# A change to a kernel

A Trainium2 kernel in raw Bass. Each change is traced through the code before it is run; then its result is given, and at the end why.

## The inputs

The reference program's inputs, by name, type and shape:

~~~text
x: float32 [8, 256, 128]
ctx_1024: float32 [8, 256, 128]
pos_BxS2: int32 [8, 256]
mask_Bx1xSxS2_ik1: int32 [8, 1, 256, 256]
mask_Bx1x1xS2_ff1: float32 [8, 1, 1, 256]
L0_attn_head_dim_mask: int32 [128]
L0_attn_w_q: float32 [128, 128]
L0_attn_w_k: float32 [128, 128]
L0_attn_w_v: float32 [128, 128]
L0_attn_w_o: float32 [128, 128]
L0_xattn_wq: float32 [128, 128]
L0_xattn_wk: float32 [128, 128]
L0_xattn_wv: float32 [128, 128]
L0_xattn_wo: float32 [128, 128]
L0_xattn_bq: float32 [128]
L0_xattn_bk: float32 [128]
L0_xattn_bv: float32 [128]
L0_xattn_bo: float32 [128]
L0_ffn_Wg: float32 [128, 8]
L0_ffn_W1: float32 [8, 128, 512]
L0_ffn_b1: float32 [8, 512]
L0_ffn_W2: float32 [8, 512, 128]
L0_ffn_b2: float32 [8, 128]
L1_attn_w_aq: float32 [128, 8, 128]
L1_attn_w_ak: float32 [128, 8, 128]
L1_attn_w_av: float32 [128, 8, 128]
L1_attn_w_ao: float32 [8, 128, 128]
L1_xattn_W_Q: float32 [128, 128]
L1_xattn_b_Q: float32 [128]
L1_xattn_W_K: float32 [128, 128]
L1_xattn_b_K: float32 [128]
L1_xattn_W_V: float32 [128, 128]
L1_xattn_b_V: float32 [128]
L1_xattn_W_O: float32 [128, 128]
L1_xattn_b_O: float32 [128]
L1_ffn_w_gate: int32 [384, 128]
L1_ffn_w_up: int32 [384, 128]
L1_ffn_w_down: int32 [128, 384]
L2_attn_W_in: float32 [128, 32]
L2_attn_b_in: float32 [32]
L2_attn_W_dt1: float32 [128, 64]
L2_attn_b_dt1: float32 [64]
L2_attn_W_dt2: float32 [64, 128]
L2_attn_b_dt2: float32 [128]
L2_attn_A: float32 [1, 1, 128, 16]
L2_attn_D: float32 [128]
L2_xattn_w_q: float32 [128, 128]
L2_xattn_b_q: float32 [128]
L2_xattn_w_k: float32 [128, 128]
L2_xattn_b_k: float32 [128]
L2_xattn_w_v: float32 [128, 128]
L2_xattn_b_v: float32 [128]
L2_xattn_w_o: float32 [128, 128]
L2_xattn_b_o: float32 [128]
L2_ffn_q_w: float32 [128, 128]
L2_ffn_q_b: float32 [128]
L2_ffn_k_w: float32 [128, 64]
L2_ffn_k_b: float32 [64]
L2_ffn_v_w: float32 [128, 64]
L2_ffn_v_b: float32 [64]
L2_ffn_o_w: float32 [128, 128]
L2_ffn_o_b: float32 [128]
L2_ffn_router_w: float32 [128, 8]
L2_ffn_router_b: float32 [8]
L2_ffn_w1: float32 [8, 128, 256]
L2_ffn_b1: float32 [8, 256]
L2_ffn_w2: float32 [8, 256, 128]
L2_ffn_b2: float32 [8, 128]
L3_attn_q_w: float32 [128, 128]
L3_attn_q_b: float32 [128]
L3_attn_k_w: float32 [128, 128]
L3_attn_k_b: float32 [128]
L3_attn_v_w: float32 [128, 128]
L3_attn_v_b: float32 [128]
L3_attn_out_w: float32 [128, 128]
L3_attn_out_b: float32 [128]
L3_attn_rel_emb: float32 [32, 16]
L3_attn_grep_w: float32 [8, 8]
L3_attn_grep_b: float32 [8]
L3_attn_grep_a: float32 [1, 16, 1, 1]
L3_xattn_Wq: float32 [128, 128]
L3_xattn_bq: float32 [128]
L3_xattn_Wk: float32 [128, 128]
L3_xattn_bk: float32 [128]
L3_xattn_Wv: float32 [128, 128]
L3_xattn_bv: float32 [128]
L3_xattn_Wo: float32 [128, 128]
L3_xattn_bo: float32 [128]
L3_ffn_w_gate: float32 [512, 128]
L3_ffn_w_up: float32 [512, 128]
L3_ffn_w_down: float32 [128, 512]
~~~

## The kernel

This version passes the check below. Parts that the changes do not touch are left out, as marked.

~~~python
from contextlib import ExitStack
import concourse.bass as bass
from concourse import mybir
F32 = mybir.dt.float32
BF16 = mybir.dt.bfloat16
F32R = mybir.dt.float32r
I32 = mybir.dt.int32
U32 = mybir.dt.uint32
ALU = mybir.AluOpType
ACT = mybir.ActivationFunctionType
AX = mybir.AxisListType
P = 128
B = 8
S = 256
D = 128
NT = B * S // P
BIG = 1.0e30
E = 8
CAPACITY = 256
# ... lines 20 to 28 left out
        self.bias, self.rope, self.causal, self.clip, self.keymask = bias, rope, causal, clip, keymask
# ... lines 30 to 142 left out
def weight_places():
# ... lines 144 to 149 left out
    place = {"const": 0}
# ... lines 151 to 155 left out
class Line:
    def __init__(self, eng, sem):
        self.eng, self.sem, self.n = eng, sem, 0
    def did(self, ins):
        ins.then_inc(self.sem, 1)
        self.n += 1
    def wait(self):
        self.eng.wait_ge(self.sem, self.n)
    def step(self, ins):
        self.did(ins)
        self.wait()
PAIRS = 8
# ... lines 168 to 209 left out
        each.update(xT_psum=1, xT=1)
    if n[-1] != "r":
        each.update(var=1, rstd=1)
# ... lines 213 to 219 left out
def due(g, offset, per=PAIRS):
    b, rest = divmod(g - offset, per)
# ... lines 222 to 236 left out
def decoder(nc, wpack, x_in, ctx_in, mask_in, kmask_in, pos_in, hdm_in, wint_in, out):
    ctx = ExitStack()
    with ctx:
# ... lines 240 to 242 left out
        def sem(name):
            if name not in sems:
                sems[name] = ctx.enter_context(nc.semaphore(name))
            return sems[name]
        W = sb("W", [P, WIDTH])
        x_tok = sb("x_tok", [P, NT, D])
# ... lines 249 to 251 left out
        QT = sb("QT", [P, 8, S])
# ... lines 253 to 272 left out
        onesb = sb("onesb", [P, P], BF16)
        onesf = sb("onesf", [P, P])
        tri = sb("tri", [P, P], BF16)
# ... lines 276 to 278 left out
        big = sb("big", [P, 8192])
# ... lines 280 to 296 left out
        slot_of = sb("slot_of", [P, 2, NT], I32)
        combT = sb("combT", [E, S])
        rt = sb("rt", [P, 6, NT, E])
        rts = sb("rts", [P, 6, NT])
        ohb = sb("ohb", [P, 2, NT, E], BF16)
# ... lines 302 to 310 left out
        PS = ctx.enter_context(nc.psum_tensor("PS", [P, 8, 512], F32))
# ... lines 312 to 315 left out
        x_done = sem("x_done")
        w_in = (sem("w_in_even"), sem("w_in_odd"), sem("w_in_const"))
        def loaded(g):
            if g == "const":
                return w_in[2], 16
            k = STAGES.index(g)
            return w_in[k % 2], 16 * sum(s in SPAN for s in STAGES[k % 2:k + 1:2])
        x_loaded, ctx_loaded, small_loaded = sem("x_loaded"), sem("ctx_loaded"), sem("small_loaded")
        consts, dve_consts = sem("consts"), sem("dve_consts")
# ... lines 325 to 331 left out
        def w(name, a=0, b=None, rows=P):
            at, n, g = COLS[name]
            at += PLACE[g] - SPAN[g][0]
            b = n if b is None else b
            return W[0:rows, at + a:at + b]
        ident = w("ident")
        mask_row = W[64:65, PLACE["const"] + COLS["mask_row"][0]:PLACE["const"] + COLS["mask_row"][0] + P]
        def tile2(i, b=None):
# ... lines 340 to 345 stand in the diff
            if what in ("decay", "gain"):
                at = 1024 * (t % 4 + (4 if what == "gain" else 0))
                return big[:, at:at + 1024]
            return (QT if what == "x" else V)[:, :, :].rearrange("p a b -> p (a b)")[:, 1024 * (t % 2):1024 * (t % 2) + 1024]
        def ffn_xT(b):
            return QT[:, 6 + b % 2, :]
# ... lines 352 to 363 left out
        def row_scales(b):
            return rt[:, 0, b, 0:2], rt[:, 1, b, 0:2], rt[:, 2, b, 0:2]
# ... lines 366 to 395 left out
        fetched = big[:, 4096:8192].rearrange("p (k t d) -> p k t d", k=2, t=NT)
# ... lines 397 to 408 left out
        def place(m):
# ... lines 410 to 427 left out
        def _(sp):
            sp.dma_start(x_tok[:, :, :], x_in).then_inc(x_loaded, 16)
            def load(g):
                if g in SPAN:
                    a, b = SPAN[g]
                    sp.dma_start(W[:, PLACE[g]:PLACE[g] + b - a], wpack[:, a:b]).then_inc(loaded(g)[0], 16)
# ... lines 434 to 441 left out
            for k, s in enumerate(STAGES):
                if k + 1 < len(STAGES):
                    sp.wait_ge(x_done, base[s])
# ... lines 445 to 448 left out
                if s == "L0f":
                    by_slot = x_slots.rearrange("(c p) d -> p c d", p=P)
                    sp.wait_ge(sem("L0f_scattered"), 16 * 2 * NT)
                    for k, (a, b) in enumerate(((0, 4), (4, 16))):
                        sp.dma_start(big[:, a * P:b * P].rearrange("p (c d) -> p c d", d=D), by_slot[:, a:b, :])\
                          .then_inc(sem(f"L0f_in{k}"), 16)
                    for e in range(E):
                        sp.wait_ge(sem("L0f_copied"), y_copied(e))
                        sp.dma_start(y_slots[CAPACITY * e:CAPACITY * (e + 1), :].rearrange("(j p) d -> p j d", p=P),
# ... lines 458 to 464 left out
            sp.wait_ge(x_done, last_x - 2)
            sp.dma_start(out[:, 0:12, :], x_tok[:, 0:12, :]).then_inc(out_sent, 16)
            sp.wait_ge(x_done, last_x)
            sp.dma_start(out[:, 12:16, :], x_tok[:, 12:16, :]).then_inc(out_sent, 16)
            sp.wait_ge(out_sent, 32)
        @block.gpsimd
        def _(pool):
# ... lines 472 to 481 stand in the diff
                nc.gpsimd.memset(causalT[:, :], 0.0).then_inc(consts, 1)
                pool.wait_ge(consts, EARLY + 3)
                nc.gpsimd.affine_select(out=SEL[:, :, :], in_=SEL[:, :, :], compare_op=ALU.not_equal, fill=1.0,
                                        base=0, pattern=[[-1, 16], [0, P]], channel_multiplier=1).then_inc(consts, 1)
                pool.wait_ge(consts, EARLY + 4)
                nc.gpsimd.affine_select(out=causal[:, :, :], in_=causal[:, :, :], compare_op=ALU.is_ge, fill=-BIG,
                                        base=0, pattern=[[128, 2], [-1, S]], channel_multiplier=1).then_inc(consts, 1)
                pool.wait_ge(consts, EARLY + 5)
                nc.gpsimd.affine_select(out=causalT[:, :], in_=causalT[:, :], compare_op=ALU.is_ge, fill=-BIG,
                                        base=0, pattern=[[1, P]], channel_multiplier=-1).then_inc(consts, 1)
# ... lines 492 to 494 left out
            def turned_stage(a):
# ... lines 496 to 498 left out
                def skip(i):
                    pool.wait_ge(sem("t_xb"), at("t_xb", i - 1)) if i >= 2 else None
                    if a.pool_tail and i >= 2:
                        pool.wait_ge(x_done, base[n] + i - 1)
                    elif a.tail and i >= 2:
                        pool.wait_ge(sem("t_y_read"), at("t_y_read", i - 1))
                    pool.wait_ge(*x_ready(n, i))
# ... lines 506 to 509 left out
                def residual(b):
                    pool.wait_ge(sem("t_y_read"), at("t_y_read", b + 1))
                    pool.wait_ge(sem("t_xb"), at("t_xb", b + 1))
                    if b:
                        pool.wait_ge(x_done, base[n] + b)
                    nc.gpsimd.tensor_tensor(res[:, :, :], resb[:, :, :], XB[:, b % 2, :, :], ALU.add).then_inc(sem("t_sum"), 1)
                def normalise(b):
# ... lines 517 to 520 left out
                    ins.then_inc(x_done, 1)
# ... lines 522 to 528 left out
                pool.wait_ge(*loaded(n))
# ... lines 530 to 564 left out
            def wide_stage(a):
# ... lines 566 to 574 left out
                def rotate(u):
                    pool.wait_ge(sem("w_swap"), at("w_swap", u + 1))
                    nc.gpsimd.tensor_tensor(RTW[:, u % 4, 1, :], QT[:, u % 4, :], w(f"{n}_sink"), ALU.mult).then_inc(sem("w_turned_k"), 1)
# ... lines 578 to 581 left out
                pool.wait_ge(*loaded(n))
# ... lines 583 to 589 left out
            def L2a():
# ... lines 591 to 596 left out
                def root(b):
                    pool.wait_ge(sem("var"), before(n, "var") + b + 1)
                    if b:
                        pool.wait_ge(x_done, base[n] + b)
# ... lines 601 to 608 left out
            def twice(i):
                if i >= 2:
                    pool.wait_ge(sem("L2f_first"), i - 1)
                pool.wait_ge(*x_ready("L2f", i))
                nc.gpsimd.tensor_scalar(XB[:, i % 2, :, :], x_tok[:, 2 * i:2 * i + 2, :], 2.0, None, ALU.mult)\
# ... lines 614 to 620 left out
            def L0f():
                n = "L0f"
                def fetch(i):
                    if i >= 3:
                        pool.wait_ge(sem(f"{n}_combined"), i - 2)
                    for t in (2 * i, 2 * i + 1):
                        for k in range(2):
                            nc.gpsimd.indirect_dma_start(fetched[:, k, t, :], None, y_slots,
# ... lines 629 to 638 stand in the diff
                pool.wait_ge(sem(f"{n}_stored"), 16 * E)
                for i in range(B + 2):
                    if i < B:
                        fetch(i)
                    if i >= 2:
                        inverse_root(n, i - 2)
            def L1f():
                n = "L1f"
                for b in range(B):
                    inverse_root(n, b)
                    pool.wait_ge(sem("rstd"), before(n, "rstd") + b + 1)
                    for j in range(2):
                        ins = nc.gpsimd.tensor_scalar(x_tok[:, 2 * b + j, :], res[:, j, :], mv[:, j, 0:1], rstd[:, j:j + 1],
                                                      ALU.subtract, ALU.mult)
                    ins.then_inc(x_done, 1)
            def L3a():
                n = "L3a"
                pool.wait_ge(*loaded(n))
                pool.wait_ge(x_done, base[n])
                nc.gpsimd.tensor_tensor(On[:, :, :].rearrange("p a (b d) -> p (a b) d", b=8), x_tok[:, :, :],
                                        w(f"{n}_bo").unsqueeze(1).broadcast_to([P, NT, D]), ALU.add).then_inc(sem(f"{n}_xb"), 1)
# ... lines 660 to 670 left out
            def L3f():
                n = "L3f"
                def subtract(b):
# ... lines 674 to 679 left out
                def normalise(b):
# ... lines 681 to 685 left out
                    ins.then_inc(x_done, 1)
# ... lines 687 to 710 left out
        def _(pe):
            pe.wait_ge(*loaded("const"))
            pe.wait_ge(dve_consts, 1)
            def wide_stage(a):
# ... lines 715 to 717 left out
                def fold():
                    pe.wait_ge(*loaded(n))
# ... lines 720 to 727 left out
                def turn_x(b):
                    pe.wait_ge(*x_ready(n, b))
                    if b == 0:
                        if a.causal:
                            pe.wait_ge(consts, CONSTS)
# ... lines 733 to 822 left out
            def turned_stage(a):
# ... lines 824 to 842 left out
                def turn_x(b):
                    if b == 0:
                        pe.wait_ge(*loaded(n))
                        pe.wait_ge(ctx_loaded, 16)
                        y_taken()
                    pe.wait_ge(*x_ready(n, b))
# ... lines 849 to 856 left out
                def spread_angles(b):
                    if b == 0:
                        pe.wait_ge(*loaded(n))
# ... lines 860 to 965 left out
                def scores(gm, ge):
# ... lines 967 to 975 left out
                    if e and ge >= LATE_PAIRS:
                        pe.wait_ge(sem("t_max"), at("t_max", PAIRS * B))
# ... lines 978 to 1022 left out
                def values(T):
                    b, t = T // 4, T % 4
                    pe.wait_ge(sem("t_probs"), at("t_probs", (4 if a.clip else 2) * (T + 1)))
# ... lines 1026 to 1042 left out
                def turn_outputs(b, part):
                    if part == 0:
                        pe.wait_ge(sem("t_outputs"), at("t_outputs", 4 // G * (b + 1)))
                        pe.wait_ge(sem("t_stack"), at("t_stack", min(4 * (b + 2) + (1 if a.clip else 3), 4 * B)))
# ... lines 1047 to 1079 left out
                for g in range(first_step(a), last_step(a)):
# ... lines 1081 to 1085 left out
                    def outputs_of(part):
                        if (b := due(g, a.out_at + part - a.clip)) is not None:
# ... lines 1088 to 1103 left out
                    if a.clip:
                        outputs_of(1)
                        turns_of_outputs()
                        units_of()
                        if (b := due(g, X_AT)) is not None:
                            turn_x(b)
                        if (b := due(g, CAP_AT)) is not None:
# ... lines 1111 to 1116 stand in the diff
                            turn_shift((g - 3) // 2)
                        units_of()
                        outputs_of(0)
                    else:
                        outputs_of(1)
                        turns_of_outputs()
# ... lines 1123 to 1128 left out
                    if not a.clip:
                        if g < 0:
                            stream_on(MAXB[0], 4 * (g % 2))
                        elif n == "L3x" and g == 0:
                            pe.wait_ge(sem("L3f_wsum"), 1)
                            nc.tensor.matmul(PS[:, OUTB, 0:3], onesf[:, :], rts[:, 4, 0:3], start=True, stop=True)\
                              .then_inc(sem("L3f_wmean_psum"), 1)
                        elif g < PAIRS:
                            if n == "L3x":
                                pe.wait_ge(sem("L3f_wmean"), 1)
                            if n != "L3x" or g >= 3:
                                stream_on(OUTB, 4)
                        elif g >= PAIRS * B:
# ... lines 1142 to 1171 stand in the diff
                        pe.wait_ge(sem(f"{n}_copied"), x_copied(e - 2))
                    for j in range(2):
                        mm = nc.tensor.transpose(PS[:, (2, 6)[e % 2], j * P:(j + 1) * P], slot_x(e)[:, j, :], ident)
                    mm.then_inc(sem(f"{n}_xe_psum"), 1)
                def first_layer(e):
                    pe.wait_ge(sem(f"{n}_copied"), x_copied(e))
# ... lines 1178 to 1183 left out
                def second_layer(e):
# ... lines 1185 to 1188 left out
                    for j in range(2):
                        for c in range(4):
                            nc.tensor.matmul(PS[:, bank, j * P:(j + 1) * P], QT[:, hidden(e, c), j * P:(j + 1) * P],
# ... lines 1192 to 1195 left out
                pe.wait_ge(consts, CONSTS)
# ... lines 1197 to 1205 left out
            def L2f():
# ... lines 1207 to 1212 left out
                mm.then_inc(sem(f"{n}_lg_psum"), 1)
# ... lines 1214 to 1255 left out
            def scan_turn_x(b):
                pe.wait_ge(*x_ready("L2a", b))
                if b == 0:
                    pe.wait_ge(*loaded("L2a"))
# ... lines 1260 to 1276 left out
            def L1f():
                n = "L1f"
                GATE, UP, XTB = 0, 2, 4
                def turn(b):
                    pe.wait_ge(x_done, base[n] - B + b + 1)
# ... lines 1282 to 1379 left out
            def L3a():
# ... lines 1381 to 1440 left out
                pe.wait_ge(*loaded(n))
                pe.wait_ge(x_done, base[n])
# ... lines 1443 to 1520 left out
        def _(act):
# ... lines 1522 to 1525 left out
            def wide_stage(a):
# ... lines 1527 to 1529 left out
                def scale_output():
                    act.wait_ge(*loaded(n))
# ... lines 1532 to 1542 left out
                def copy_x(b):
                    act.wait_ge(sem("t_xT_psum"), at("t_xT_psum", b + 1))
                    nc.scalar.copy(OT[:, b, :], PS[:, XVB, 0:S]).then_inc(sem("t_xT"), 1)
# ... lines 1546 to 1575 left out
                def copy_pt(u):
# ... lines 1577 to 1580 left out
                    nc.scalar.copy(PTW[:, u % 4, 0:cols], PS[:, PTB[u % 2], 0:cols]).then_inc(sem("w_pt"), 1)
# ... lines 1582 to 1597 left out
            def turned_stage(a):
# ... lines 1599 to 1609 left out
                def outputs(T):
# ... lines 1611 to 1616 left out
                    nc.scalar.copy(OT[:, 4 + 2 * (b % 2) + t // a.shared, :], PS[:, OUTB, 0:S]).then_inc(sem("t_outputs"), 1)
# ... lines 1618 to 1627 left out
                def copy_cap(b):
                    act.wait_ge(sem("t_cap_psum"), at("t_cap_psum", b + 1))
                    if b >= 2:
                        act.wait_ge(sem("t_clipped"), at("t_clipped", PAIRS * (b - 1)))
                    nc.scalar.copy(capT[:, b % 2, :], PS[:, SHB, :]).then_inc(sem("t_capT"), 1)
                def copy_x(b):
# ... lines 1634 to 1640 left out
                    nc.scalar.copy(xT[:, :], PS[:, SHB, 0:S]).then_inc(sem("t_xT"), 1)
                def copy_rot(b):
# ... lines 1643 to 1645 left out
                    nc.scalar.copy(ROT, PS[:, SHB, :]).then_inc(sem("t_rot"), 1)
                def high(b, k):
                    x, t0 = "qk"[k % 2], 2 * (k // 2)
                    if b >= 2:
                        act.wait_ge(sem("t_turned"), at("t_turned", PAIRS * (b - 2) + 4 * (k // 2 + 1)))
# ... lines 1651 to 1657 left out
                def copy_on(b):
# ... lines 1659 to 1661 left out
                    nc.scalar.copy(xs[0:rows, :, :].rearrange("p j c -> p (j c)"), PS[0:rows, SHB, 0:S]).then_inc(sem("t_oT"), 1)
                def copy_y(b):
# ... lines 1664 to 1666 left out
                    nc.scalar.copy(resb[:, :, :].rearrange("p j c -> p (j c)"), PS[:, SHB, 0:S]).then_inc(sem("t_y_read"), 1)
# ... lines 1668 to 1671 left out
                act.wait_ge(*loaded(n))
                act.wait_ge(sem("t_ready"), TURNED.index(n) + 1)
                for g in range(first_step(a), last_step(a)):
# ... lines 1675 to 1679 left out
                    else:
# ... lines 1681 to 1683 left out
                        if 0 <= g - a.lag < PAIRS * B:
# ... lines 1685 to 1691 left out
                    if a.clip:
                        for u in range(4):
                            if (b := due(g, a.unit_at[u] + 1)) is not None:
                                high(b, u)
                    if (b := due(g, a.ot_at)) is not None:
                        copy_on(b)
                    if not a.tail and (b := due(g, a.y_at)) is not None:
                        add_bias(b)
                    if a.pool_tail and (b := due(g, a.y_at)) is not None:
# ... lines 1701 to 1712 stand in the diff
                    act.wait_ge(sem(f"{n}_h_psum"), e + 1)
                    if e >= 2:
                        act.wait_ge(sem(f"{n}_ye"), e - 1)
                    for c in range(4):
                        ins = nc.scalar.activation(QT[:, hidden(e, c), :],
                                                   PS[:, (GA, GB)[e % 2] + c // 2, (c % 2) * S:(c % 2 + 1) * S],
                                                   ACT.Gelu_apprx_tanh, bias=w(f"{n}_b1", 4 * e + c, 4 * e + c + 1))
                    ins.then_inc(sem(f"{n}_h"), 1)
            def L2f():
                n = "L2f"
                turned_stage(ATTNS[n])
                def gelu(k):
# ... lines 1725 to 1728 left out
                    for c in range(2):
                        ins = nc.scalar.activation(QT[:, 2 * (k % 4) + c, :], PS[:, k % 4, c * S:(c + 1) * S], ACT.Gelu,
                                                   bias=w(f"{n}_b1", 2 * e + c, 2 * e + c + 1))
                    ins.then_inc(sem(f"{n}_h"), 1)
                act.wait_ge(sem("logits_shifted"), {"L0f": 1, "L2f": 2}[n])
                nc.scalar.activation(rt[:, 1, :, :], rt[:, 0, :, :], ACT.Exp).then_inc(sem("logits_exp"), 1)
                for k in range(B * E):
                    gelu(k)
                    if k % E == 4:
# ... lines 1738 to 1740 left out
                        nc.scalar.copy(combT[:, :], PS[0:E, 7, 0:S]).then_inc(sem(f"{n}_combT"), 1)
            def scan_turned_x(b):
# ... lines 1743 to 1745 left out
                nc.scalar.copy(xN(b), PS[:, 7, 0:S]).then_inc(sem("L2a_x"), 1)
            def scan_projected(b):
# ... lines 1748 to 1750 left out
                else:
                    act.wait_ge(*loaded("L2a"))
# ... lines 1753 to 1764 left out
            def L1f():
                n = "L1f"
                for b in range(B):
# ... lines 1768 to 1770 left out
                    nc.scalar.activation(QT[:, 0:3, :], halves_of(0), ACT.Silu).then_inc(sem(f"{n}_silu"), 1)
# ... lines 1772 to 1777 left out
            def L2a():
# ... lines 1779 to 1790 left out
                def scaled(t):
# ... lines 1792 to 1802 left out
                act.wait_ge(*loaded(n))
# ... lines 1804 to 1818 left out
            def L3a():
                n = "L3a"
                act.wait_ge(*loaded(n))
                def copy_x(c):
                    act.wait_ge(sem(f"{n}_front_psum"), c + 1)
                    nc.scalar.copy(QT[:, 2 * c:2 * c + 2, :].rearrange("p a b -> p (a b)"), PS[:, c, :]).then_inc(sem(f"{n}_front"), 1)
# ... lines 1825 to 1849 left out
                for g in range(4):
                    act.wait_ge(sem(f"{n}_shift"), g + 1)
                    for k in range(4):
                        ins = nc.scalar.activation(group_tiles(x_tok, g)[:, k, :], group_sum(g)[:, k, :], ACT.Identity,
                                                   bias=group_small(g, 44, 4)[:, k:k + 1], scale=group_small(g, 40, 4)[:, k:k + 1])
                        if k % 2:
                            ins.then_inc(x_done, 1)
            def L3f():
                n = "L3f"
                def copy_n(b):
                    act.wait_ge(sem(f"{n}_nT_psum"), b + 1)
                    nc.scalar.copy(n_turned(b)[:, 0:S], PS[:, 6, :].bitcast(BF16)[:, 0:S]).then_inc(sem(f"{n}_nT"), 1)
                def silu(b):
                    for j in range(2):
# ... lines 1864 to 1866 left out
                        nc.scalar.activation(h_of(QT, b, j), PS[:, 2 * j, :], ACT.Silu,
                                             scale=rts[:, 2, 2 * b + j:2 * b + j + 1]).then_inc(sem(f"{n}_silu"), 1)
# ... lines 1869 to 1892 left out
        def _(dve):
            dve.wait_ge(small_loaded, 96)
            dve.wait_ge(*loaded("const"))
            line = Line(dve, sem("t_dve"))
            nc.vector.tensor_copy(identb[:, :], ident).then_inc(dve_consts, 1)
            nc.vector.tensor_copy(hdm[:, :], hdm_i[:, :]).then_inc(dve_consts, 1)
            dve.wait_ge(x_loaded, 16)
            nc.vector.memset(veps[:, :], 0.0).then_inc(x_done, 1)
# ... lines 1901 to 1903 left out
            def moments(ch, bo, res=res):
# ... lines 1905 to 1909 left out
                ch.wait()
# ... lines 1911 to 1913 left out
                ch.wait()
                nc.vector.tensor_scalar(veps[:, :], mv[:, :, 1], 1e-5, None, ALU.add).then_inc(sem("var"), 1)
            def normalise(s, i, ch, res=res):
                dve.wait_ge(sem("rstd"), before(s, "rstd") + i + 1)
                for j in range(2):
# ... lines 1919 to 1923 left out
                    else:
                        ch.wait()
                        ins.then_inc(x_done, 1)
            def scalings(n):
                dve.wait_ge(*loaded(n))
                for k, x in enumerate("qk"):
                    line.did(nc.vector.tensor_scalar(NB[:, k, :], w(f"{n}_b{x}"), w(f"nlo_{x}"), None, ALU.mult))
                line.wait()
                dve.sem_inc(sem("t_ready"), 1)
            def wide_stage(a):
# ... lines 1934 to 1956 left out
                def inverse(u):
                    dve.wait_ge(sem("t_probs"), at("t_probs", u + 1))
                    nc.vector.reciprocal(rsum[:, u % 16, :], sums[:, u % 16, :]).then_inc(sem("w_inverse"), 1)
                def residual(b):
                    dve.wait_ge(sem("t_values"), at("t_values", H * (b + 1)))
                    nc.vector.tensor_tensor((res, resb)[b % 2][:, :, :], both(PS[:, YB, 0:S]),
                                            x_tok[:, 2 * b:2 * b + 2, :], ALU.add).then_inc(sem("t_y_read"), 1)
                dve.wait_ge(*loaded(n))
                for s in range(W_X_AT, H * B + W_LAST):
# ... lines 1966 to 1977 left out
                    if (b := due(s, H - 1 + W_Y_AT, H)) is not None:
                        dve.wait_ge(sem("t_y_read"), at("t_y_read", b + 1))
                        if b:
                            dve.wait_ge(x_done, base[n] + b)
                        moments(line, None, (res, resb)[b % 2])
            def turned_stage(a):
# ... lines 1984 to 1995 left out
                def shift(T):
# ... lines 1997 to 2003 left out
                    nc.vector.tensor_tensor(lo, m, hi, ALU.subtract).then_inc(sem("t_shift"), 1)
# ... lines 2005 to 2024 left out
                def clip(g):
                    dve.wait_ge(sem("t_turned"), at("t_turned", g + 1))
                    if g % PAIRS == 0:
                        dve.wait_ge(sem("t_capT"), at("t_capT", g // PAIRS + 1))
# ... lines 2029 to 2107 left out
                if n == "L3x":
                    scalings(n)
                    dve.wait_ge(x_done, base[n])
                for g in range(first_step(a), last_step(a)):
# ... lines 2112 to 2144 left out
                    if a.pool_tail:
                        if (b := due(g, a.y_at + 1)) is not None:
                            dve.wait_ge(sem("t_sum"), at("t_sum", b + 1))
                            if b:
                                dve.wait_ge(x_done, base[n] + b)
# ... lines 2150 to 2191 left out
            def top2(T, ch, count=None):
                def r(k):
                    return rt[:, k, 0:T, :]
                def c(k):
                    return rts[:, k, 0:T]
                def wide(k):
                    return c(k).unsqueeze(2).broadcast_to([P, T, E])
                ch.step(nc.vector.tensor_reduce(c(0), r(1), AX.X, ALU.add))
                ch.step(nc.vector.reciprocal(c(1), c(0)))
                ch.step(nc.vector.tensor_tensor(r(1), r(1), wide(1), ALU.mult))
                for k in range(2):
                    ch.step(nc.vector.tensor_reduce(c(2 + k), r(1), AX.X, ALU.max))
                    ch.step(nc.vector.tensor_tensor(r(4), r(1), wide(2 + k), ALU.is_equal))
                    ch.step(nc.vector.tensor_tensor(r(4), r(4), w("w8").unsqueeze(1).broadcast_to([P, T, E]), ALU.mult))
                    ch.step(nc.vector.tensor_reduce(c(4), r(4), AX.X, ALU.max))
                    ch.step(nc.vector.tensor_tensor(r(2 + k), r(4), wide(4), ALU.is_equal))
                    if k == 0:
                        ch.step(nc.vector.scalar_tensor_tensor(r(1), r(2), -2.0, r(1), ALU.mult, ALU.add))
            def shares(T, ch, eps):
                def c(k):
                    return rts[:, k, 0:T]
                ch.step(nc.vector.tensor_tensor(c(4), c(2), c(3), ALU.add))
                ch.step(nc.vector.tensor_scalar(c(4), c(4), eps, None, ALU.add))
                ch.step(nc.vector.reciprocal(c(5), c(4)))
                for k in (2, 3):
                    ch.did(nc.vector.tensor_tensor(c(k), c(k), c(5), ALU.mult))
                ch.wait()
            def weigh(T, ch, eps, dst, sig):
                shares(T, ch, eps)
                for k in (2, 3):
                    ch.did(nc.vector.tensor_tensor(rt[:, k, 0:T, :], rt[:, k, 0:T, :],
                                                   rts[:, k, 0:T].unsqueeze(2).broadcast_to([P, T, E]), ALU.mult))
                ch.wait()
# ... lines 2225 to 2280 stand in the diff
                        dve.wait_ge(sem(f"{n}_h_psum"), e - 1)
                    nc.vector.tensor_copy(slot_xT(e), PS[:, (2, 6)[e % 2], 0:S]).then_inc(sem(f"{n}_copied"), 1)
                def copy_y(e):
                    dve.wait_ge(sem(f"{n}_ye"), e + 1)
                    nc.vector.tensor_copy(slot_y(e), PS[:, (5, 7)[e % 2], 0:S]).then_inc(sem(f"{n}_copied"), 1)
# ... lines 2286 to 2291 left out
                def combine(i):
                    r = (res, resb)[i % 2]
                    dve.wait_ge(sem(f"{n}_fetched{i % 3}"), 64 * (i // 3 + 1))
                    for j in range(2):
                        line.did(nc.vector.scalar_tensor_tensor(r[:, j, :], fetched[:, 0, 2 * i + j, :], rts[:, 2, 2 * i + j:2 * i + j + 1],
                                                                x_tok[:, 2 * i + j, :], ALU.mult, ALU.add))
                    line.wait()
                    for j in range(2):
                        ins = nc.vector.scalar_tensor_tensor(r[:, j, :], fetched[:, 1, 2 * i + j, :], rts[:, 3, 2 * i + j:2 * i + j + 1],
# ... lines 2301 to 2309 left out
            def L2f():
                n = "L2f"
                turned_stage(ATTNS[n])
                dve.wait_ge(sem(f"{n}_lg_psum"), 1)
# ... lines 2314 to 2316 left out
                nc.vector.tensor_tensor(rt[:, 0, :, :], rt[:, 0, :, :], rts[:, 0, :].unsqueeze(2).broadcast_to([P, NT, E]),
                                        ALU.subtract).then_inc(sem("logits_shifted"), 1)
                dve.wait_ge(sem("logits_exp"), {"L0f": 1, "L2f": 2}[n])
                top2(NT, line)
                weigh(NT, line, 1e-8, comb[:, :, :], sem("t_dve"))
                line.n += 1
                line.wait()
# ... lines 2324 to 2380 left out
            def scan_constants():
                dve.wait_ge(*loaded("L2a"))
# ... lines 2383 to 2395 left out
            def scan_states():
                for i in range(16):
                    line.did(nc.vector.tensor_scalar(by_state[:, i, :], ident, negmax[:, i, 1:2], None, ALU.mult))
                line.wait()
            def L1f():
# ... lines 2401 to 2406 left out
                def product(b):
# ... lines 2408 to 2411 left out
                    nc.vector.tensor_tensor(QT[:, 3:6, :], QT[:, 0:3, :], halves_of(2), ALU.mult).then_inc(sem(f"{n}_h"), 1)
                def residual(b):
                    dve.wait_ge(sem("y"), before(n, "y") + b + 1)
                    dve.wait_ge(x_done, base[n] + b)
# ... lines 2416 to 2435 left out
            def L2a():
# ... lines 2437 to 2455 left out
                def residual(b):
                    dve.wait_ge(sem(f"{n}_summed"), 4 * (b + 1))
                    dve.wait_ge(x_done, base[n] + b)
                    nc.vector.tensor_tensor(res[:, :, :], both(PS[:, 6, 0:S]), x_tok[:, 2 * b:2 * b + 2, :], ALU.add)\
                      .then_inc(sem(f"{n}_y_read"), 1)
                def deviations(b):
# ... lines 2462 to 2464 left out
                    line.wait()
# ... lines 2466 to 2468 left out
                def norm(b):
# ... lines 2470 to 2473 left out
                    ins.then_inc(x_done, 1)
# ... lines 2475 to 2497 left out
            def L3a():
                n = "L3a"
                def prepare():
# ... lines 2501 to 2508 left out
                    line.wait()
# ... lines 2510 to 2553 left out
                def deviations(g):
# ... lines 2555 to 2563 left out
                    line.wait()
                    for k in range(4):
                        line.did(nc.vector.bn_aggr(group_small(g, 24 + 2 * k, 2), group_small(g, 6 * k, 6)))
                    line.wait()
# ... lines 2568 to 2574 left out
                dve.wait_ge(*loaded(n))
                dve.wait_ge(x_done, base[n])
# ... lines 2577 to 2596 left out
            def L3f_weight_sums():
                dve.wait_ge(*loaded("L3f"))
# ... lines 2599 to 2602 left out
                line.wait()
# ... lines 2604 to 2620 left out
            def L3f_quantise(first, last):
                dve.wait_ge(x_done, base["L3f"] - B + last // 2)
# ... lines 2623 to 2634 left out
            def L3f():
                n = "L3f"
                def gated(b):
                    for j in range(2):
                        dve.wait_ge(sem(f"{n}_silu"), 2 * b + j + 1)
                        nc.vector.scalar_tensor_tensor(h_of(QT, b, j), PS[:, 2 * j + 1, :], rts[:, 3, 2 * b + j:2 * b + j + 1],
                                                       h_of(QT, b, j), ALU.mult, ALU.mult).then_inc(sem(f"{n}_up"), 1)
# ... lines 2642 to 2655 left out
                def residual(b):
                    dve.wait_ge(sem("y"), before(n, "y") + b + 1)
                    dve.wait_ge(x_done, base[n] + max(b - 1, 0))
# ... lines 2659 to 2662 left out
                    line.wait()
                    dve.wait_ge(x_done, base[n] + b)
# ... lines 2665 to 2853 left out
~~~

## The check

Each version is built for the chip and then run in the instruction-level simulator with its race detector on. The run must end, and the outputs must be finite and agree with the reference within bounds. A version can fail by a data race, a semaphore race, a deadlock, NaN or inf, wrong values, a read of memory that it has not written, or a refusal by the build. The simulator fills memory that was never written with NaN and refuses most reads of bytes that still belong to an earlier tile.

## Change 1, to the kernel above

~~~diff
--- before.py
+++ after.py
@@ -340,6 +340,8 @@
             return x_tok[:, bass.ds(2 * i, 2), :]
         base = {s: 8 * k + 1 for k, s in enumerate(STAGES)}
         last_x = 8 * len(STAGES) + 1
+        def logit_bank(t):
+            return 5 if t >= NT - 2 else t // 4
         def x_ready(n, b):
             return x_done, base[n] if n in ("L0a", "L3x") else base[n] - B + b + 1
         def chunk(what, t):
@@ -472,10 +474,10 @@
             nc.gpsimd.memset(mhalf[:, :], -0.5).then_inc(consts, 1)
             nc.gpsimd.memset(onesb[:, :], 1.0).then_inc(consts, 1)
             nc.gpsimd.memset(onesf[:, :], 1.0).then_inc(consts, 1)
-            nc.gpsimd.memset(tri[:, :], 1.0).then_inc(consts, 1)
+            nc.gpsimd.memset(tri[:, :], -1.0).then_inc(consts, 1)
             pool.wait_ge(consts, 4)
             nc.gpsimd.affine_select(out=tri[:, :], in_=tri[:, :], compare_op=ALU.is_ge, fill=0.0,
-                                    base=0, pattern=[[1, P]], channel_multiplier=-1).then_inc(consts, 1)
+                                    base=-1, pattern=[[-1, P]], channel_multiplier=1).then_inc(consts, 1)
             def later_consts():
                 nc.gpsimd.memset(SEL[:, :, :], 0.0).then_inc(consts, 1)
                 nc.gpsimd.memset(causal[:, :, :], 0.0).then_inc(consts, 1)
@@ -629,10 +631,10 @@
                                                          bass.IndirectOffsetOnAxis(slot_of[:, k, t:t + 1], 0),
                                                          bounds_check=E * CAPACITY - 1, oob_is_err=False)\
                               .then_inc(sem(f"{n}_fetched{i % 3}"), 16)
-                pool.wait_ge(sem(f"{n}_slots"), 2)
                 pool.wait_ge(sem(f"{n}_cleared"), 16)
-                for t in range(NT):
-                    for k in range(2):
+                for k in range(2):
+                    pool.wait_ge(sem(f"{n}_slots"), 2 * k + 2)
+                    for t in range(NT):
                         nc.gpsimd.indirect_dma_start(x_slots, bass.IndirectOffsetOnAxis(slot_of[:, k, t:t + 1], 0),
                                                      x_tok[:, t, :], None, bounds_check=E * CAPACITY - 1, oob_is_err=False)\
                           .then_inc(sem(f"{n}_scattered"), 16)
@@ -1111,6 +1113,13 @@
                             turn_cap(b)
                         if g % 2 and 0 <= (g - a.values_at) // 2 < 4 * B:
                             values((g - a.values_at) // 2)
+                        if g == PAIRS * B + 2:
+                            logit_turns(0, 4)
+                        elif g == PAIRS * B + 4:
+                            logit_turns(4, 8)
+                            logit_turns(8, 12)
+                        elif g == PAIRS * B + 6:
+                            logit_turns(12, 14)
                         outputs_of(0)
                     elif g % 2:
                         if 0 <= (g - 3) // 2 < 4 * B:
@@ -1142,30 +1151,36 @@
                             stream_on(XB_BANK, 3)
                 if not a.clip and n != "L3x":
                     stream_on(XB_BANK, 10)
+            def logit_turns(a, b):
+                pe.wait_ge(*x_ready("L0f", (b - 1) // 2))
+                for t in range(a, b):
+                    mm = nc.tensor.transpose(PS[:, logit_bank(t), (t % 4) * P:(t % 4 + 1) * P], x_tok[:, t, :], ident)
+                mm.then_inc(sem("L0f_lg_psum"), 1)
+            def logits(a, b):
+                pe.wait_ge(*loaded("L0f"))
+                pe.wait_ge(sem("L0f_lg"), {4: 1, 8: 2, 12: 3, 14: 4, 16: 5}[b])
+                for t in range(a, b):
+                    mm = nc.tensor.matmul(PS[:, 4, t * E:(t + 1) * E], QT[:, t // 2, (t % 2) * P:(t % 2 + 1) * P],
+                                          w("L0f_wg"), start=True, stop=True)
+                if b == NT:
+                    mm.then_inc(sem("L0f_lg_psum"), 1)
             def L0f():
                 n = "L0f"
-                pe.wait_ge(*loaded(n))
-                pe.wait_ge(x_done, base[n])
-                for c in range(4):
-                    for k in range(4):
-                        mm = nc.tensor.transpose(PS[:, c, k * P:(k + 1) * P], x_tok[:, 4 * c + k, :], ident)
-                    mm.then_inc(sem(f"{n}_lg_psum"), 1)
-                for c in range(4):
-                    pe.wait_ge(sem(f"{n}_lg"), c + 1)
-                    for k in range(4):
-                        t = 4 * c + k
-                        mm = nc.tensor.matmul(PS[:, 4, t * E:(t + 1) * E], QT[:, t // 2, (t % 2) * P:(t % 2 + 1) * P],
-                                              w(f"{n}_wg"), start=True, stop=True)
-                mm.then_inc(sem(f"{n}_lg_psum"), 1)
-                pe.wait_ge(sem(f"{n}_slots"), 1)
+                logit_turns(2 * B - 2, 2 * B)
+                logits(0, 4)
+                logits(4, 8)
+                logits(8, 12)
+                logits(12, 14)
+                logits(14, 16)
                 for k in range(2):
+                    pe.wait_ge(sem(f"{n}_slots"), 2 * k + 1)
                     if k == 0:
                         pe.wait_ge(consts, EARLY)
                     nc.tensor.matmul(PS[:, 0, k * P:(k + 1) * P], tri[:, :],
                                      ohb[:, k, :, :].rearrange("p t e -> p (t e)"), start=True, stop=True)
-                    mm = nc.tensor.matmul(PS[:, 1, k * P:(k + 1) * P], onesb[:, :],
-                                          ohb[:, k, :, :].rearrange("p t e -> p (t e)"), start=True, stop=True)
-                mm.then_inc(sem(f"{n}_counts"), 1)
+                    nc.tensor.matmul(PS[:, 1, k * P:(k + 1) * P], onesb[:, :],
+                                     ohb[:, k, :, :].rearrange("p t e -> p (t e)"), start=True, stop=True)\
+                      .then_inc(sem(f"{n}_counts"), 1)
                 def turn_slots(e):
                     pe.wait_ge(sem(f"{n}_in{0 if e < 2 else 1}"), 16)
                     if e >= 2:
@@ -1701,12 +1716,20 @@
                         copy_y(b)
                     if a.clip and 0 <= g - 1 < PAIRS * B:
                         clip_exponentials(g - 1, 1)
+                    if a.clip and g == PAIRS * B + 3:
+                        logit_copy(0, 4, 1)
+                    elif a.clip and g == PAIRS * B + 5:
+                        logit_copy(4, 8, 2)
+                        logit_copy(8, 12, 3)
+            def logit_copy(a, b, nth):
+                act.wait_ge(sem("L0f_lg_psum"), nth)
+                nc.scalar.copy(QT[:, a // 2:b // 2, :].rearrange("p a b -> p (a b)"), PS[:, logit_bank(a), a % 4 * P:(a % 4 + b - a) * P])\
+                  .then_inc(sem("L0f_lg"), 1)
             def L0f():
                 n = "L0f"
                 act.wait_ge(*loaded(n))
-                for c in range(4):
-                    act.wait_ge(sem(f"{n}_lg_psum"), c + 1)
-                    nc.scalar.copy(QT[:, 2 * c:2 * c + 2, :].rearrange("p a b -> p (a b)"), PS[:, c, :]).then_inc(sem(f"{n}_lg"), 1)
+                logit_copy(12, 14, 4)
+                logit_copy(14, 16, 5)
                 act.wait_ge(sem("logits_shifted"), {"L0f": 1, "L2f": 2}[n])
                 nc.scalar.activation(rt[:, 1, :, :], rt[:, 0, :, :], ACT.Exp).then_inc(sem("logits_exp"), 1)
                 for e in range(E):
@@ -2225,56 +2248,69 @@
                 nc.vector.tensor_tensor(dst, rt[:, 2, 0:T, :], rt[:, 3, 0:T, :], ALU.add).then_inc(sig, 1)
             def L0f():
                 n = "L0f"
-                dve.wait_ge(x_done, base[n])
-                dve.wait_ge(*loaded(n))
-                line.did(nc.vector.memset(fetched[:, :, :, :], 0.0))
                 ch = line
                 logits = PS[:, 4, 0:NT * E].rearrange("p (t e) -> p t e", t=NT)
-                dve.wait_ge(sem(f"{n}_lg_psum"), 5)
+                w8 = w("w8").unsqueeze(1).broadcast_to([P, NT, E])
+                found, rest, prob, scaled = (rt[:, k, :, :] for k in (5, 2, 1, 3))
+                kept, place, row8 = (rt[:, 4, k:k + 4, :].rearrange("p a b -> p (a b)").rearrange("p (k t) -> p k t", k=2)
+                                     for k in (0, 4, 8))
+                cnt, pre = big[:, 0:128], big[:, 128:256]
+                pos = big[:, 256:384].rearrange("p (t e) -> p t e", t=NT)
+                keep_on, full = big[:, 384:512], big[:, 512:520].unsqueeze(2)
+                def by_expert(t):
+                    return t.rearrange("p (e t) -> p e t", e=E)
+                def by_tile(t):
+                    return t.rearrange("p (e t) -> p t e", e=E)
+                def wide(t):
+                    return t.unsqueeze(2).broadcast_to([P, NT, E])
+                def choose(k, of):
+                    ch.step(nc.vector.tensor_tensor(found, of, wide(rts[:, k, :]), ALU.is_equal))
+                    ch.step(nc.vector.tensor_tensor(found, found, w8, ALU.mult))
+                    ch.step(nc.vector.tensor_reduce(row8[:, k, :], found, AX.X, ALU.max))
+                    nc.vector.tensor_tensor(ohb[:, k, :, :], found, wide(row8[:, k, :]), ALU.is_equal)\
+                      .then_inc(sem(f"{n}_slots"), 1)
+                def slots(k):
+                    dve.wait_ge(sem(f"{n}_counts"), k + 1)
+                    ch.step(nc.vector.tensor_copy(by_expert(cnt), PS[:, 1, k * P:(k + 1) * P].rearrange("p (t e) -> p e t", e=E)))
+                    if k:
+                        ch.step(nc.vector.tensor_tensor(by_expert(cnt)[:, :, 0:1], by_expert(cnt)[:, :, 0:1], full, ALU.add))
+                    ch.step(nc.vector.tensor_tensor_scan(pre, keep_on, cnt, 0.0, ALU.mult, ALU.add))
+                    ch.step(nc.vector.tensor_tensor(pos, PS[:, 0, k * P:(k + 1) * P].rearrange("p (t e) -> p t e", e=E),
+                                                    by_tile(pre), ALU.add))
+                    ch.step(nc.vector.tensor_tensor(pos, pos, ohb[:, k, :, :], ALU.mult))
+                    ch.step(nc.vector.tensor_reduce(place[:, k, :], pos, AX.X, ALU.add))
+                    ch.step(nc.vector.tensor_scalar(kept[:, k, :], place[:, k, :], float(CAPACITY), None, ALU.is_le))
+                    ch.step(nc.vector.scalar_tensor_tensor(place[:, k, :], row8[:, k, :], -float(CAPACITY), place[:, k, :],
+                                                           ALU.mult, ALU.add))
+                    ch.step(nc.vector.scalar_tensor_tensor(place[:, k, :], kept[:, k, :], -2.0 * E * CAPACITY, place[:, k, :],
+                                                           ALU.mult, ALU.add))
+                    nc.vector.tensor_scalar(slot_of[:, k, :], place[:, k, :], float(E * CAPACITY - 1 + 2 * E * CAPACITY), None,
+                                            ALU.add).then_inc(sem(f"{n}_slots"), 1)
+                line.did(nc.vector.memset(keep_on, 1.0))
+                line.wait()
+                line.did(nc.vector.memset(by_expert(keep_on)[:, :, 0:1], 0.0))
+                dve.wait_ge(sem(f"{n}_lg_psum"), 6)
                 ch.step(nc.vector.tensor_reduce(rts[:, 0, :], logits, AX.X, ALU.max))
-                nc.vector.tensor_tensor(rt[:, 0, :, :], logits, rts[:, 0, :].unsqueeze(2).broadcast_to([P, NT, E]),
-                                        ALU.subtract).then_inc(sem("logits_shifted"), 1)
+                choose(0, logits)
+                nc.vector.tensor_tensor(rt[:, 0, :, :], logits, wide(rts[:, 0, :]), ALU.subtract)\
+                  .then_inc(sem("logits_shifted"), 1)
+                dve.wait_ge(sem(f"{n}_slots"), 1)
+                ch.step(nc.vector.scalar_tensor_tensor(rest, ohb[:, 0, :, :], -BIG, logits, ALU.mult, ALU.add))
+                ch.step(nc.vector.tensor_reduce(rts[:, 1, :], rest, AX.X, ALU.max))
+                slots(0)
+                choose(1, rest)
                 dve.wait_ge(sem("logits_exp"), {"L0f": 1, "L2f": 2}[n])
-                top2(NT, ch)
-                nc.vector.tensor_copy(ohb[:, :, :, :], rt[:, 2:4, :, :]).then_inc(sem(f"{n}_slots"), 1)
-                dve.wait_ge(sem(f"{n}_counts"), 1)
-                cnt = big[:, 0:256].rearrange("p (k t e) -> p k t e", k=2, t=NT)
-                pre = big[:, 256:512].rearrange("p (k t e) -> p k t e", k=2, t=NT)
-                ch.step(nc.vector.tensor_copy(big[:, 0:256], PS[:, 1, 0:256]))
-                a, b = cnt, pre
-                for d in (1, 2, 4, 8):
-                    ch.did(nc.vector.tensor_copy(b[:, :, 0:d, :], a[:, :, 0:d, :]))
-                    for k in range(2):
-                        ch.did(nc.vector.tensor_tensor(b[:, k, d:NT, :], a[:, k, d:NT, :], a[:, k, 0:NT - d, :], ALU.add))
-                    ch.wait()
-                    a, b = b, a
-                ch.step(nc.vector.tensor_scalar(big[:, 512:520], a[:, 0, NT - 1, :], float(CAPACITY), None, ALU.min))
-                pos = big[:, 768:1024].rearrange("p (k t e) -> p k t e", k=2, t=NT)
-                ch.did(nc.vector.tensor_copy(big[:, 768:1024], PS[:, 0, 0:256]))
-                ch.wait()
+                ch.did(nc.vector.tensor_scalar(full[:, :, 0], by_expert(pre)[:, :, NT - 1], float(CAPACITY), None, ALU.min))
+                ch.step(nc.vector.tensor_reduce(rts[:, 0, :], prob, AX.X, ALU.add))
+                slots(1)
+                ch.step(nc.vector.reciprocal(rts[:, 1, :], rts[:, 0, :]))
+                ch.step(nc.vector.tensor_tensor(prob, prob, wide(rts[:, 1, :]), ALU.mult))
                 for k in range(2):
-                    ch.did(nc.vector.tensor_tensor(pos[:, k, 1:NT, :], pos[:, k, 1:NT, :], a[:, k, 0:NT - 1, :], ALU.add))
-                ch.wait()
-                ch.step(nc.vector.tensor_tensor(pos[:, 1, :, :], pos[:, 1, :, :],
-                                                big[:, 512:520].unsqueeze(1).broadcast_to([P, NT, E]), ALU.add))
-                kept = big[:, 1024:1280].rearrange("p (k t e) -> p k t e", k=2, t=NT)
-                first_of = w("w8").unsqueeze(1).broadcast_to([P, NT, E])
-                one_hot = rt[:, 2:4, :, :]
-                ch.step(nc.vector.tensor_scalar(big[:, 1024:1280], big[:, 768:1024], float(CAPACITY), None, ALU.is_le))
-                for k in range(2):
-                    ch.did(nc.vector.scalar_tensor_tensor(pos[:, k, :, :], first_of, -float(CAPACITY), pos[:, k, :, :],
-                                                          ALU.mult, ALU.add))
-                ch.wait()
-                ch.did(nc.vector.tensor_tensor(kept, kept, one_hot, ALU.mult))
-                ch.step(nc.vector.tensor_tensor(pos, pos, one_hot, ALU.mult))
-                keep_of, place_of = rt[:, 4, 0:4, :].rearrange("p a b -> p (a b)"), rt[:, 4, 4:8, :].rearrange("p a b -> p (a b)")
-                ch.did(nc.vector.tensor_reduce(keep_of.rearrange("p (k t) -> p k t", k=2), kept, AX.X, ALU.add))
-                ch.step(nc.vector.tensor_reduce(place_of.rearrange("p (k t) -> p k t", k=2), pos, AX.X, ALU.add))
-                ch.step(nc.vector.scalar_tensor_tensor(place_of, keep_of, -2.0 * E * CAPACITY, place_of, ALU.mult, ALU.add))
-                ch.step(nc.vector.tensor_scalar(place_of, place_of, float(E * CAPACITY - 1 + 2 * E * CAPACITY), None, ALU.add))
-                nc.vector.tensor_copy(slot_of[:, :, :].rearrange("p k t -> p (k t)"), place_of).then_inc(sem(f"{n}_slots"), 1)
+                    ch.step(nc.vector.tensor_tensor(scaled, prob, ohb[:, k, :, :], ALU.mult))
+                    ch.step(nc.vector.tensor_reduce(rts[:, 2 + k, :], scaled, AX.X, ALU.add))
                 shares(NT, ch, 1e-9)
-                ch.step(nc.vector.tensor_tensor(rts[:, 2:4, :], rts[:, 2:4, :], keep_of.rearrange("p (k t) -> p k t", k=2), ALU.mult))
+                ch.step(nc.vector.tensor_tensor(rts[:, 2:4, :], rts[:, 2:4, :], kept, ALU.mult))
+                line.did(nc.vector.memset(fetched[:, :, :, :], 0.0))
                 def copy_x(e):
                     dve.wait_ge(sem(f"{n}_xe_psum"), e + 1)
                     if e >= 2:
~~~

### Trace

1. Inventory, in diff order.
   - New `logit_bank(t)`: bank 5 for tiles 14 and 15, else `t // 4`.
   - `tri` becomes -1 with a different `affine_select`.
   - Pool scatters with k outermost, waiting on `L0f_slots` 2 then 4.
   - PE in a clip stage gains `logit_turns` at g = 66, 68, 70 (banks 0 to 3, `L0f_lg_psum`).
   - PE `L0f` turns the last tiles, makes logits in bank 4, and counts per k (`L0f_slots`, `L0f_counts`).
   - ACT copies into `QT` at g = 67 and 69, then twice in `L0f`.
   - DVE routing is rewritten over `rt`, `rts`, `ohb`, `big[:, 0:520]`, banks 0, 1 and 4; the `fetched` memset moves later.

2. `tri`. Keep condition: `-1 + p - i >= 0`, so `tri[p,i]` = -1 for p > i, else 0. The matmul gives minus the number of later tokens of the tile. With `pre` inclusive of tile t, `pos = pre - later` is the inclusive rank, as the old form gave. At p = 127 it equals `pre`; at p = 0 it is `pre` minus tokens 1..127. The value -1 is exact in bf16. The number of `consts` increments is unchanged. The printed lines show no other reader of `tri`; left-out lines could hold one.

3. `L0f_lg_psum` counts. (0,4) gives 1, (4,8) 2, (8,12) 3, (12,14) 4, (14,16) 5, final logits 6. ACT waits 1, 2, 3, 4, 5 in that order; DVE waits 6. `logits` waits `L0f_lg` 1 to 5 for b = 4, 8, 12, 14, 16. All agree.

4. Indices of the last tiles. Tiles 12 and 13 use bank 3, columns 0:256, copied to `QT[:, 6]`. Tiles 14 and 15 use bank 5, columns 256:512; `a % 4 * P` = 256 and `b - a` = 2 give the same range, copied to `QT[:, 7]`. `logits` reads `QT[:, t // 2]`, 6 and 7. Can PE write the bank that ACT reads for tiles 12 and 13? Bank 5 differs from bank 3, so no collision there.

5. `x_ready("L0f", (b-1)//2)`. For b = 4: `base - 6`, blocks 0 and 1. b = 8: `base - 4`. b = 12: `base - 2`. b = 14: `base - 1`. b = 16: `base`. Each covers exactly the tiles transposed, so `x_tok` is read after its normalisation.

6. Deadlock from these early waits? At g = 70 PE waits for block 6, whose work is issued at 48 plus an offset, and block 7's at 56 plus it. The wait is safe if block 6's offsets are below about 22. ACT at 69 waits only for PE's step 68, which needs block 5, at 40 plus the offset. The offsets and `last_step` are left out, as is which stages have `clip`. No contradiction is printed.

7. Banks 0 to 3 and `QT` in the clip tail. Scores end at g = 63. The transposes take bank 0 at 66, 1 and 2 at 68, 3 at 70, with no explicit wait for an ACT or DVE reader except those PE meets in `values` (`t_probs`). ACT's last `clip_exponentials` is for 63, at its step 64. PE finishes matmuls in program order by the Trainium skill's TensorE page. The score banks' map is left out; this remains a possible conflict, not a shown one.

8. Slots handshake. DVE increments: `choose(0)` 1, `slots(0)` 2, `choose(1)` 3, `slots(1)` 4. PE waits 1 then 3; Pool waits 2 then 4. DVE waits counts 1 inside `slots(0)` and 2 inside `slots(1)`. PE's k = 1 matmuls need slots 3, issued after `slots(0)` has read banks 0 and 1 with stepped waits. No cycle and no bank overlap. SP's total of 16 * 2 * NT is still met. Pool reads `slot_of[:, 0]` while DVE writes `slot_of[:, 1]`, disjoint bytes.

9. DVE operands. `found` compares PSUM logits with SBUF; `rest` takes `ohb` and PSUM logits; `pos` takes PSUM and `pre`. Each has one PSUM tensor, as the Trainium skill's PSUM page requires. The narrow output `ohb` lies in SBUF. The bf16 selection holds 0 and 1, exact.

10. Scan. `keep_on` is all 1, then 0 at tile 0 of each expert (waits between the memsets, and `ch.step` waits before use). The layout is (e t), so the sum restarts at each expert: 128 entries, 8 resets. For k = 1, `full` [P,8,1] is added to tile 0's count, shifting the whole expert by `min(count, 256)`. `full` is written before `slots(1)`, from `pre` of k = 0, and stepped. Correct.

11. Slot values. With `w8` = 8 - e as the old formula implies, `place - 256*row8 + 2047` is 256e + rank - 1. A dropped token keeps +4096 and is out of bounds. `kept`, `place`, `row8` use rows 0:4, 4:8, 8:12 of `rt[:, 4]`, 32 values each, no overlap. `found` is rt 5, `rest` rt 2, `scaled` rt 3. `rest` is dead after `choose(1)` before anything reuses it.

12. Shares. `prob` is exp times the reciprocal of its sum, read after `logits_exp`. `rts[:, 0]` is overwritten only after that wait, which implies the subtraction completed. `rts[:, 1]` is replaced only after `choose(1)`. The selected probabilities go to rts 2 and 3 and are multiplied by `kept`. Matches the old result.

13. Removed DVE waits on `x_done` and `loaded(n)`. Waiting for `lg_psum` 6 carries both, through PE's waits. Only the `keep_on` memsets in `big[:, 384:512]` come before it. Could an older reader of `big` remain? DVE has already completed its work on block 7, downstream of that stage's PE and ACT work; the exact users of `big` are left out.

14. `big` against the DMA. SP overwrites `big[:, 0:2048]` after all scatters, hence after slots 4; every DVE use of `big[:, 0:520]` precedes that by stepped waits. The `fetched` memset on 4096:8192 precedes `copy_x` and `copy_y` on DVE. The skill calls that queue strict FIFO, and Pool's fetch waits for `stored`, downstream of `copy_y`. Closed.

15. Forecast. Arithmetic, counts and handshakes all close. The riskiest new access is the transposes into banks 0 to 3, with the `QT` copies, during the clip tail. The printed closure is their placement after step 64 together with PE's order and the `t_probs` waits; the bank map is unseen. A pass is most likely, with a data race next.

Verdict before the run: it passes the check (chance of passing: 77 in 100).

### Result

The version passed the check.

## Why change 1 passed

A near version failed with a data race:

~~~text
PsumBankConflict: PSUM bank conflict (core 0): PE WRITE(PS) and the earlier Activation READ(PS) both use PSUM bank 3, partitions 0-31, and nothing orders them: the earlier instruction is Activation instruction #273 and engine PE is only synchronized with Activation instructions through #272.
Prior Instruction I-14279 : ACT TensorCopy wait:S[L0f_lg_psum]>=4 out=[dt.float32@QT_set+1536:[[2048, 128], [1, 256]]] in=[dt.float32@PS_set+1536:[[4096, 128], [1, 256]]]  update:S[L0f_lg]++1
[cut]
~~~

From that version to this one:

~~~diff
--- before.py
+++ after.py
@@ -341,4 +341,6 @@
         base = {s: 8 * k + 1 for k, s in enumerate(STAGES)}
         last_x = 8 * len(STAGES) + 1
+        def logit_bank(t):
+            return 5 if t >= NT - 2 else t // 4
         def x_ready(n, b):
             return x_done, base[n] if n in ("L0a", "L3x") else base[n] - B + b + 1
@@ -1153,5 +1155,5 @@
                 pe.wait_ge(*x_ready("L0f", (b - 1) // 2))
                 for t in range(a, b):
-                    mm = nc.tensor.transpose(PS[:, t // 4, (t % 4) * P:(t % 4 + 1) * P], x_tok[:, t, :], ident)
+                    mm = nc.tensor.transpose(PS[:, logit_bank(t), (t % 4) * P:(t % 4 + 1) * P], x_tok[:, t, :], ident)
                 mm.then_inc(sem("L0f_lg_psum"), 1)
             def logits(a, b):
@@ -1722,5 +1724,5 @@
             def logit_copy(a, b, nth):
                 act.wait_ge(sem("L0f_lg_psum"), nth)
-                nc.scalar.copy(QT[:, a // 2:b // 2, :].rearrange("p a b -> p (a b)"), PS[:, a // 4, a % 4 * P:(a % 4 + b - a) * P])\
+                nc.scalar.copy(QT[:, a // 2:b // 2, :].rearrange("p a b -> p (a b)"), PS[:, logit_bank(a), a % 4 * P:(a % 4 + b - a) * P])\
                   .then_inc(sem("L0f_lg"), 1)
             def L0f():
~~~

The place most easily broken is PE's start of `L0f`. `logit_turns(2 * B - 2, 2 * B)` writes tiles 14 and 15 after waiting only for `x_ready`. PE's first wait on `L0f_lg` comes later, in `logits`. Nothing there orders PE behind ACT's `logit_copy(12, 14, 4)`.

The line that keeps it right is `return 5 if t >= NT - 2 else t // 4`. Tiles 12 and 13 stay in bank 3, tiles 14 and 15 go to bank 5, and `logit_copy` uses the same function.

In the near version both used `t // 4` and `a // 4`, so all four tiles shared bank 3. The named ACT instruction waits `L0f_lg_psum` >= 4, reads 256 columns at offset 1536 (3 * 512) and writes `QT` at 1536 (6 * 256): it is `logit_copy(12, 14, 4)`. The message prints no PE instruction; the other party is likely the transpose of tile 14. It would write columns 256 onward, disjoint from the columns read. The rule, in the message and in the Trainium skill's PSUM page, is by bank and 32-partition quadrant, so disjoint columns do not help. The old code finished all four transposes of a bank before one copy, which protected it.

The trace in hindsight. The forecast was right. Step 4 decided it: it asked whether PE could write the bank that ACT reads for tiles 12 and 13, and closed it by bank 5 against bank 3. It did not say that no wait orders the pair, nor check earlier users of bank 5; step 15 ranked the clip tail as riskier.

Steps 6, 7 and 13 rested on left-out offsets, bank map and users of `big`. Step 14's "Closed" leans on left-out DVE lines. Step 11 took the values of `w8` from the old formula. The run settles the deadlock and bank-conflict doubts for the simulator only; a chip run is not run.

To carry over. When a group of PSUM writes and its one copy are split into smaller pieces so that the stages overlap, check for each later write whether an earlier piece's copy from the same bank is awaited, whatever columns each uses. If no wait orders them, they need one, or different banks or 32-partition quadrants.
